# A change to a kernel

A Trainium2 kernel in raw Bass. Each change is traced through the code before it is run; then its result is given, and at the end why.

## The inputs

From the reference program:

~~~python
kernel_name = 'mk_flamingo_gated_d2_seqx_r4_80f387'
~~~

The reference program's inputs, by name, type and shape:

~~~text
x: float32 [8, 112, 512]
ctx_2048: float32 [8, 375, 512]
g_xattn: float32 [2]
g_ffn: float32 [2]
L0_xattn_decay: float32 []
L0_xattn_W_in: float32 [512, 512]
L0_xattn_b_in: float32 [512]
L0_xattn_W_out: float32 [512, 512]
L0_xattn_b_out: float32 [512]
L0_xattn_gamma: float32 [512]
L0_xattn_beta: float32 [512]
L0_ffn_router_w: float32 [32, 512]
L0_ffn_gate_w: float32 [32, 192, 512]
L0_ffn_up_w: float32 [32, 192, 512]
L0_ffn_down_w: float32 [32, 512, 192]
L1_xattn_W_fc: float32 [512, 512]
L1_xattn_b_fc: float32 [512]
L1_xattn_W_q: float32 [512, 512]
L1_xattn_b_q: float32 [512]
L1_xattn_W_k: float32 [512, 512]
L1_xattn_b_k: float32 [512]
L1_xattn_W_v: float32 [512, 512, 1, 1]
L1_xattn_b_v: float32 [512]
L1_ffn_w_router: float32 [2, 512]
L1_ffn_w_fc: float32 [2, 2048, 512]
L1_ffn_w_proj: float32 [2, 512, 2048]
~~~

## The kernel

This version passes the check below. Parts that the changes do not touch are left out, as marked.

~~~python
from contextlib import ExitStack
import numpy as np
import concourse.bass as bass
from concourse import mybir
F32 = mybir.dt.float32
BF16 = mybir.dt.bfloat16
I32 = mybir.dt.int32
U32 = mybir.dt.uint32
ACT = mybir.ActivationFunctionType
ALU = mybir.AluOpType
AX = mybir.AxisListType
B, S, T, D = 8, 112, 375, 512
N = B * S
P = 128
KD = D // P
E0, TOP, I0 = 32, 4, 192
E1, HID = 2, 2048
H, DG = 16, 32
TC = T // 3
UB = H // 2
GB = H // 4
EPS = 1e-5
SCALE = 1.0 / float(np.sqrt(DG))
NB0 = (N * TOP + E0 * (P - 1)) // P
NB0 += NB0 % 2
NP0 = NB0 // 2
NPL = E0 // 2
NB1 = (N + E1 * (P - 1)) // P
IH = I0 // 2
CH = 512
NCH = HID // CH
GU = KD * 2 * I0
# ... lines 33 to 35 left out
C_BIN, C_BFC, C_BQ, C_BK, C_GX, C_GF, C_DEC, C_PID = 0, 4, 8, 12, 16, 18, 20, 21
NCOL = 24
FILLS = (NB0 - E0) // 4 * 16
T_LAST, T_DONE = 62, 64
A_X = 0
A_K = A_X + B * D
A_V = A_K + B * KD * T
A_W = A_V + 3 * B * D
A_WFC, A_WQ, A_WK, A_WV = (A_W + i * KD * D for i in range(4))
A_SUP = A_WV + KD * D
A_C = A_SUP + KD * T
A_Z = A_C + 2 * KD * D
A_HT = A_Z + B * D
A_FREE = A_HT + KD * N
A_END = A_FREE + RW0
A_RING = [A_FREE, A_C, A_Z + 4 * D + 4 * I0 + 4 * P + 2 * D, A_V + 3 * (B - 2) * D]
A_CST = A_C + 3600
A_G0 = [a + i * D for a in (A_FREE, A_C) for i in range(4)]
A_BV = A_FREE + 4 * D
A_REF = A_WK
A_QT = A_C
A_CH = [A_W, A_K]
A_XT1 = A_K + RW1
A_Y1 = A_XT1 + NB1 * D
A_L1 = A_Y1 + NB1 * D
def build(nc, x_in, ctx_in, wfc_in, wq_in, wk_in, wv_in, win_in, wout_in, cols_in, gamma_in, beta_in,
          bout_in, bv_in, rw0_in, rw1_in, gu_in, dn_in, ch_in, ident_in, sel_in, iota_in, tri_in, ones_in, out):
    h0_dram = nc.dram_tensor("h0_rows", [N, D], F32, kind="Internal").ap()
    y0_dram = nc.dram_tensor("y0_slots", [NB0 * P, D], F32, kind="Internal").ap()
    h1_dram = nc.dram_tensor("h1_rows", [N, D], F32, kind="Internal").ap()
    y1_dram = nc.dram_tensor("y1_slots", [NB1 * P, D], F32, kind="Internal").ap()
    out_rows = out.rearrange("b s d -> s b d")
    with ExitStack() as ctx:
        def sb(name, shape, dt=F32):
            return ctx.enter_context(nc.sbuf_tensor(name, shape, dt))
        def sem(name):
            return ctx.enter_context(nc.semaphore(name))
        arena = sb("arena", [P, A_END])
        def at(off, words, parts=P):
            return arena[0:parts, off:off + words]
# ... lines 76 to 103 left out
        ident = sb("ident", [P, P])
# ... lines 105 to 110 left out
        veps = sb("veps", [S, B])
# ... lines 112 to 117 left out
        lidx = sb("lidx", [P, NB0 + 2], U32)
        slot_u = sb("slot_u", [S, B * TOP], U32)
        wt = sb("wt", [S, B * TOP])
        table = sb("table", [1, 96], I32)
        table2 = sb("table2", [1, 64], I32)
        idxb = sb("idxb", [P, 2], U32)
        nmx = sb("nmx", [S, 2, 2])
        psum_e = sb("psum_e", [S, 2, 4])
        rinv = sb("rinv", [S, 2, 4])
        ps = ctx.enter_context(nc.psum_tensor("ps", [P, 8, 512], F32))
        names = """ld_kv ld_wk ld_wv ld_ctx1 ld_ctx ld_x ld_sum ld_cst ld_small ld_bv gates_ready u_done kv_mm kv_ev
            ch_ready s1_mm s1_ready sum_mm sum_ready bc_mm y_added beta_ready bv_ready z_ready x_based veps_ready rstd_ready h_ready h_stored
            tr_mm tr_ev lg_mm lg_ev ediff_ready eexp_ready ready_m rank_mm ready_r list_mm list_ready dve_done
            pool_done w_ready x0_landed x1_landed t_mm t_ev u_mm silu_done h_mul h_mm h_ev d_mm y_ev y0_stored y1_stored
            w0_landed w1_landed w2_landed w3_landed gath0 gath1 gath2 gath3 gath4 gath5 gath6 gath7 comb_done
            ref_mm ref_ev rt_mm rt_add qk0_landed qk1_landed s_mm mx_ready e_done pt_mm pt_ev pv_mm o_ev f_mm o_done
            c0_landed c1_landed ln_done dve_seen t1_mm t1_ev u1_mm half_done l_done h1_mm h1_ev d1_mm y1_ev y1_done out_ready out_stored
            lidx_copied idx_seen zeros_ready bq_ready r0_landed r1_landed l1_idx pe_seen zero_ready filled summ_zeroed""".split()
        sems = {n: sem(n) for n in names}
        q = type("Sems", (), sems)
        block = ctx.enter_context(nc.Block())
        def dispatch_views(E, C, NB):
            pairs = B * C
            off = [A_Z]
            def take(words, parts=S):
                a = off[0]
                off[0] += words
                assert off[0] <= A_FREE
                return at(a, words, parts)
# ... lines 147 to 176 left out
        def pair(off, words, parts=P):
            return [at(off + i * words, words, parts) for i in range(2)]
# ... lines 179 to 186 left out
        A_AT = A_Z
# ... lines 188 to 190 left out
        A_VB = A_AT + 4 * T + 7 * S
        vb = [at(A_VB + i * 3 * D, 3 * D, TC).rearrange("p (c d) -> p c d", c=3) for i in range(2)]
        A_KB = A_VB + 6 * D
        kb = [at(A_KB + i * KD * T, KD * T).rearrange("p (k t) -> p k t", k=KD) for i in range(2)]
        A_QB = A_KB + 2 * KD * T
        qb = [at(A_QB + i * 2 * KD * S, 2 * KD * S).rearrange("p (k a s) -> p k a s", k=KD, a=2) for i in range(2)]
        assert A_QB + 4 * KD * S <= A_END
        refT = at(A_REF, KD * N).rearrange("p (k n) -> p k n", k=KD)
        qT = at(A_QT, KD * N).rearrange("p (k n) -> p k n", k=KD)
        xT1 = at(A_XT1, NB1 * D).rearrange("p (j k n) -> p j k n", j=NB1, k=KD)
        y1 = at(A_Y1, NB1 * D).rearrange("p (j d) -> p j d", j=NB1)
        hf = pair(A_L1, CH)
        lk = pair(A_L1 + 2 * CH, CH)
        aT = [a.rearrange("p (k n) -> p k n", k=KD) for a in pair(A_L1 + 4 * CH, CH)]
        xg1 = [at(A_L1 + 6 * CH + i * D, D) for i in range(2)]
        g1 = [at(A_RING[0] - 8 * D + i * D, D, S) for i in range(8)]
        assert A_L1 + 6 * CH + 2 * D <= A_W
        gx0, gx1, gf0, gf1 = (gates[0:S, i:i + 1] for i in range(4))
        def last_pair(eng):
            return eng.value_load(table[0:1, T_LAST:T_LAST + 1], min_val=NPL - 1, max_val=NP0 - 1)
        @block.sync
        def _(sp):
            def load(dst, src, s):
                sp.dma_start(dst, src).then_inc(s, 16)
            load(cols[:], cols_in, q.ld_kv)
            load(wfc, wfc_in.rearrange("p (k d) -> p k d", k=KD), q.ld_kv)
# ... lines 217 to 232 left out
            load(wq, wq_in.rearrange("p (k d) -> p k d", k=KD), q.ld_small)
            sp.wait_ge(q.zero_ready, 1)
            slots = y0_dram.rearrange("(j p) d -> p j d", p=P)
            zeros4 = zero_rows.rearrange("p (o d) -> p o d", o=1).to_broadcast([P, 4, D])
            for j in range(E0, NB0, 4):
                sp.dma_start(slots[:, j:j + 4], zeros4).then_inc(q.filled, 16)
            sp.wait_ge(q.sum_mm, 1)
            load(iota, iota_in[:, 0:P], q.ld_cst)
# ... lines 241 to 247 left out
            def load_expert(e, slot):
                dst = at(A_RING[slot], GU)
                sp.dma_start(dst, gu_in[bass.ds(e, 1)].rearrange("e p n -> (e p) n")).then_inc(landed[slot], 16)
                dst = at(A_RING[slot] + GU, 2 * D, IH)
                sp.dma_start(dst, dn_in[bass.ds(e, 1)].rearrange("e p n -> (e p) n")).then_inc(landed[slot], 16)
            load_expert(0, 0)
            load_expert(1, 1)
            load_expert(3, 3)
            sp.wait_ge(q.list_ready, 1)
            load_expert(2, 2)
            for e in range(NR0 - 1):
                sp.wait_ge(landed[e], 32)
                sp.sem_inc(q.w_ready, 1)
            def next_expert(e, slot, rounds):
                ahead = (slot + NR0 - 1) % NR0
                sp.wait_ge(landed[ahead], rounds)
                sp.sem_inc(q.w_ready, 1)
                done = sp.value_load(table[0:1, bass.ds(e + T_DONE, 1)], min_val=2, max_val=NB0 + 1)
                sp.wait_ge(q.d_mm, done)
                load_expert(e + NR0, slot)
# ... lines 268 to 270 left out
            for e in range((E0 - NR0) // NR0 * NR0, E0 - NR0):
                next_expert(e, e % NR0, 32 * ((e + NR0 - 1) // NR0 + 1))
            sp.wait_ge(landed[(E0 - 1) % NR0], 32 * ((E0 - 1) // NR0 + 1))
            sp.sem_inc(q.w_ready, 1)
            sp.wait_ge(q.d_mm, last_pair(sp) * 2 + 3)
            load(bv, bv_in, q.ld_bv)
            def load_chunk(c, slot, s):
                for a in range(4):
                    w = RW1 // 4
                    sp.dma_start(at(A_CH[slot] + a * w, w), ch_in[c, :, a * w:(a + 1) * w]).then_inc(s, 16)
            staged = (q.qk0_landed, q.qk1_landed)
            def stage_kv(b, par):
                s = staged[par]
                sp.dma_start(kb[par], ctxk[:, bass.ds(b, 1)].rearrange("p b k t -> p (b k) t")).then_inc(s, 16)
                sp.dma_start(vb[par], vals[:, bass.ds(b * 3, 3)]).then_inc(s, 16)
            def stage_q(b, par):
                s = staged[par]
                for h in range(4):
                    rows = slice(h * DG, (h + 1) * DG)
                    sp.dma_start(qb[par][rows, :, h % 2], qT[rows, :, bass.ds(b * S, S)]).then_inc(s, 16)
            sp.wait_ge(q.ref_mm, 8)
            sp.wait_ge(q.kv_ev, 11 * B)
            stage_kv(0, 0)
            stage_kv(1, 1)
            sp.wait_ge(q.ref_ev, 12)
            sp.wait_ge(q.zeros_ready, 1)
            stage_q(0, 0)
            stage_q(1, 1)
# ... lines 299 to 301 left out
            def store_normalized(b):
                sp.wait_ge(q.h_ready, b + (2 * B + 1))
                sp.dma_start(h1_dram[bass.ds(b * S, S), :], z1).then_inc(q.h_stored, 16)
            with sp.Fori(1, B // 2) as i:
                for par in range(2):
# ... lines 307 to 321 left out
            for j in range(NB1):
                sp.wait_ge(q.y1_ev, NB1 * (NCH - 1) + j + 1)
                sp.dma_start(y1_dram[j * P:(j + 1) * P, :], y1[:, j]).then_inc(q.y1_done, 16)
            for t in range(B):
                sp.wait_ge(q.out_ready, t + 1)
# ... lines 327 to 329 left out
        def _(pool):
            pool.memset(zero_rows, 0.0).then_inc(q.zero_ready, 1)
            pool.memset(summ, 0.0).then_inc(q.summ_zeroed, 1)
            pool.memset(mhalf[:], -0.5).then_inc(q.pool_done, 1)
            pool.wait_ge(q.pool_done, 1)
            def root(n):
                pool.wait_ge(q.veps_ready, n + 1)
                pool.tensor_tensor(rstd[:], veps[:], mhalf[:], ALU.pow).then_inc(q.rstd_ready, 1)
            root(0)
            pool.wait_ge(q.beta_ready, 1)
            for t in range(B):
                pool.tensor_tensor(x[:, t], x[:, t], beta, ALU.add).then_inc(q.x_based, 1)
            root(1)
            root(2)
            landed = (q.x0_landed, q.x1_landed)
            def token_column(j, par):
                pool.tensor_copy(idxb[:, par:par + 1], lidx[:, bass.ds(j, 1)]).then_inc(q.lidx_copied, 1)
            def gather(par, bufs, rows):
                pool.indirect_dma_start(out=bufs[par], out_offset=None, in_=rows,
                                        in_offset=bass.IndirectOffsetOnAxis(ap=idxb[:, par:par + 1], axis=0)
                                        ).then_inc(landed[par], 16)
            pool.wait_ge(q.list_ready, 1)
            pool.wait_ge(q.h_stored, 16 * B)
            for par in range(2):
                token_column(par, par)
                pool.wait_ge(q.lidx_copied, par + 1)
                gather(par, xg, h0_dram)
            def gather_pair(i):
                for par in range(2):
                    pool.wait_ge(q.t_mm, i * 2 + (par - 1))
                    token_column(i * 2 + par, par)
                    pool.wait_ge(q.lidx_copied, i * 2 + (par + 1))
                    pool.sem_inc(q.idx_seen, 1)
                    gather(par, xg, h0_dram)
# ... lines 364 to 375 left out
            for n in range(B * TOP):
                if n >= 8:
                    pool.wait_ge(q.comb_done, n - 7)
                pool.indirect_dma_start(out=g0[n % 8], out_offset=None, in_=y0_dram,
                                        in_offset=bass.IndirectOffsetOnAxis(ap=slot_u[:, n:n + 1], axis=0)
                                        ).then_inc(gath[n % 8], 16)
            root(3)
            pool.wait_ge(q.bv_ready, 1)
            for t in range(B):
                pool.tensor_tensor(x[:, t], x[:, t], bv, ALU.add).then_inc(q.x_based, 1)
            pool.wait_ge(q.x_based, 2 * B)
            pool.memset(at(A_QB, 4 * KD * S), 0.0).then_inc(q.zeros_ready, 1)
            with pool.Fori(0, B) as b:
                pool.wait_ge(q.veps_ready, b + 5)
                pool.tensor_tensor(rstd[:, 0:1], veps[:, 0:1], mhalf[:, 0:1], ALU.pow).then_inc(q.rstd_ready, 1)
            pool.wait_ge(q.list_ready, 2)
            pool.wait_ge(q.h_stored, 16 * 2 * B)
            for j in range(NB1):
                par = j % 2
                if j >= 2:
                    pool.wait_ge(q.t1_mm, j - 1)
                pool.tensor_copy(idxb[:, par:par + 1], lidx[:, j:j + 1]).then_inc(q.l1_idx, 1)
                pool.wait_ge(q.l1_idx, j + 1)
                pool.indirect_dma_start(out=xg1[par], out_offset=None, in_=h1_dram,
                                        in_offset=bass.IndirectOffsetOnAxis(ap=idxb[:, par:par + 1], axis=0)
                                        ).then_inc((q.r0_landed, q.r1_landed)[par], 16)
            pool.wait_ge(q.y1_done, 16 * NB1)
            for t in range(B):
                pool.indirect_dma_start(out=g1[t], out_offset=None, in_=y1_dram,
                                        in_offset=bass.IndirectOffsetOnAxis(ap=slot_u[:, t:t + 1], axis=0)
                                        ).then_inc(gath[t], 16)
        @block.scalar
        def _(act):
            act.wait_ge(q.ld_kv, 48)
            act.activation(gates[:, 4:5], cols[:, C_DEC:C_DEC + 1], ACT.Sigmoid).then_inc(q.gates_ready, 1)
# ... lines 411 to 434 left out
            d = disp0["m8"][:, :, 0:TOP]
            act.activation(wt[:].rearrange("p (b k) -> p b k", b=B), d, ACT.Exp).then_inc(q.eexp_ready, 1)
            kv(5)
            stored = (q.y0_stored, q.y1_stored)
            def silu(j, par):
                act.wait_ge(q.u_mm, j + 1)
                act.activation(sg[par], ps[:, 2 + par, 0:I0], ACT.Silu).then_inc(q.silu_done, 1)
            def y_out(j, par, i):
                act.wait_ge(q.d_mm, j + 2)
                if i is not None:
                    act.wait_ge(stored[par], i * 16)
                act.activation(yb[par], ps[:, 6 + par, :], ACT.Copy).then_inc(q.y_ev, 1)
                act.wait_ge(q.y_ev, j + 1)
                act.dma_start(y0_dram[bass.ds(j * P, P), :], yb[par]).then_inc(stored[par], 16)
            act.wait_ge(q.filled, FILLS)
            silu(0, 0)
            silu(1, 1)
# ... lines 452 to 454 left out
            def act_pair(i):
                for par in range(2):
                    silu(i * 2 + par, par)
                    y_out(i * 2 + (par - 2), par, i - 1)
# ... lines 459 to 466 left out
            with act.Fori(6, B) as b:
                kv(b)
            act.wait_ge(q.bq_ready, 1)
            for n in range(16):
                act.wait_ge(q.ref_mm, n + 1)
# ... lines 472 to 476 left out
            def exps(u, par, place):
                act.wait_ge(q.mx_ready, u + 1)
                for h in range(2):
                    ins = act.activation(prob[par][:, h], ps[0:S, 2 * par + h, 0:T], ACT.Exp,
                                         bias=nmx[:, par, h:h + 1],
                                         accum_out=psum_e[:, place // 2, place % 2 + 2 * h:place % 2 + 2 * h + 1])
                ins.then_inc(q.e_done, 1)
            def out_rows(u, grp, bank):
                act.wait_ge(q.pv_mm, u + 1)
                act.activation(oT, ps[:, bank, 0:S], ACT.Copy).then_inc(q.o_ev, 1)
            def exp_unit(u, n, grp, b=None):
                exps(u, n % 2, n % 4)
                if n % 2 == 0 and grp is not None:
                    out_rows(u - 1, grp, 6 + (n // 2 - 1) % 2)
                if n == 6 and b is not None:
                    turned_rows(b - 1, 7)
            def turned_rows(b, bank):
                act.wait_ge(q.tr_mm, b + (2 * B + 1))
                act.activation(hT1.rearrange("p k s -> p (k s)"), ps[:, bank, 0:KD * S], ACT.Copy).then_inc(q.tr_ev, 1)
# ... lines 496 to 503 left out
            act.activation(wt[:, 0:B], disp1["m8"][:, :, 0:1].rearrange("p b k -> p (b k)"), ACT.Exp
                           ).then_inc(q.eexp_ready, 1)
            def l1(c, j):
                s = c * NB1 + j
                act.wait_ge(q.u1_mm, s + 1)
                act.activation(hf[j % 2], ps[:, j % 2, :], ACT.Copy, scale=0.5).then_inc(q.half_done, 1)
            def l1_sq(s, par):
                act.wait_ge(q.h1_mm, s + 1)
                act.activation(aT[par].rearrange("p k n -> p (k n)"), ps[:, 2 + par, :], ACT.Square
                               ).then_inc(q.h1_ev, 1)
# ... lines 514 to 523 left out
        def _(pe):
# ... lines 525 to 570 left out
            def transposes(n, t):
                pe.wait_ge(q.h_ready, n * B + t + 1)
                for k in range(KD):
                    ins = pe.transpose(ps[:, 6 + t % 2, k * S:(k + 1) * S], z[:, t, k * P:(k + 1) * P], ident[0:S, 0:S])
                ins.then_inc(q.tr_mm, 1)
# ... lines 576 to 588 left out
            def ranks(n, v, E):
                pe.wait_ge(q.ready_m, n + 1)
                mm = v["m"].rearrange("p (b e) -> p b e", b=B)
                pe.matmul(ps[0:S, 6, 0:B * E], tri, v["m"], start=True, stop=False)
                for t in range(B - 1):
                    ins = pe.matmul(ps[0:S, 6, (t + 1) * E:B * E].rearrange("p (b e) -> p b e", e=E), ones_b[:, 0:S],
                                    mm[:, t:t + 1].to_broadcast([S, B - 1 - t, E]), start=False, stop=(t == B - 2))
                for t in range(B):
                    ins = pe.matmul(ps[:, 7, 0:E], ones_b, mm[:, t], start=(t == 0), stop=(t == B - 1))
                ins.then_inc(q.rank_mm, 1)
            def token_list(n, v, pairs, NB):
                pe.wait_ge(q.ready_r, n + 1)
                for c in range(pairs):
                    ins = pe.matmul(ps[:, 6, 0:2 * NB], v["rm"][:, c], v["q2"][:, c].rearrange("p a j -> p (a j)"),
                                    start=(c == 0), stop=(c == pairs - 1))
                ins.then_inc(q.list_mm, 1)
# ... lines 605 to 618 left out
            def blk_t(j, par, i):
                pe.wait_ge(landed[par], i * 16 + 16)
                if not isinstance(j, int) or j >= 2:
                    pe.wait_ge(q.t_ev, j - 1)
                for k in range(KD):
                    ins = pe.transpose(ps[:, par, k * P:(k + 1) * P], xg[par][:, k * P:(k + 1) * P], ident[:])
                ins.then_inc(q.t_mm, 1)
            pe.sem_inc(q.d_mm, 1)
            def blk_up(j, par, off):
                pe.wait_ge(q.t_ev, j + 1)
                if not isinstance(j, int) or j >= 2:
                    pe.wait_ge(q.h_mul, j - 1)
                for k in range(KD):
                    ins = pe.matmul(ps[:, 2 + par, 0:2 * I0], xT[par][:, k], ring[:, bass.ds(off + k * 2 * I0, 2 * I0)],
                                    start=(k == 0), stop=(k == KD - 1))
                ins.then_inc(q.u_mm, 1)
            def blk_h(j, par):
                pe.wait_ge(q.h_mul, j + 1)
                if not isinstance(j, int) or j >= 2:
                    pe.wait_ge(q.h_ev, j - 1)
                for k in range(2):
                    ins = pe.transpose(ps[0:IH, 4 + par, k * P:(k + 1) * P], hm[par][:, k * IH:(k + 1) * IH], ident[:])
                ins.then_inc(q.h_mm, 1)
            def blk_d(j, par, off, free=None):
                pe.wait_ge(q.h_ev, j + 1)
                if free is not None:
                    pe.wait_ge(q.y_ev, free)
                elif not isinstance(j, int) or j >= 2:
                    pe.wait_ge(q.y_ev, j - 1)
                for k in range(2):
                    ins = pe.matmul(ps[:, 6 + par, :], hmT[par][:, k], ring[0:IH, bass.ds(off + GU + k * D, D)],
                                    start=(k == 0), stop=(k == 1))
                ins.then_inc(q.d_mm, 1)
            def place(j):
                return pe.value_load(table2[0:1, bass.ds(j, 1)], min_val=min(A_RING), max_val=max(A_RING))
            def step(j, par, i, h=True, d=True):
                e = pe.value_load(table[0:1, bass.ds(j, 1)], min_val=0, max_val=E0 - 1)
                off = place(j)
                pe.wait_ge(q.w_ready, e + 1)
                blk_up(j, par, off)
                if h:
                    blk_h(j - 1, 1 - par)
                blk_t(j + 1, 1 - par, i + par)
                if d:
                    blk_d(j - 2, par, place(j - 2))
            pe.wait_ge(q.list_ready, 1)
            pe.wait_ge(q.kv_ev, 11 * 6)
            blk_t(0, 0, 0)
# ... lines 667 to 712 left out
            def scores(u, b2, par, n):
                if n == 0:
                    pe.wait_ge(landed_qk[par], b2 * 96 + 96)
                if not isinstance(u, int) or u >= 2:
                    pe.wait_ge(q.e_done, u - 1)
                for h in range(2):
                    g, rows = n // 2, slice(h * 2 * DG, (h + 1) * 2 * DG)
                    ins = pe.matmul(ps[0:S, 2 * (n % 2) + h, 0:T], qb[par][rows, g, n % 2], kb[par][rows, g],
                                    start=True, stop=True)
                ins.then_inc(q.s_mm, 1)
            def turn_probs(u, n):
                pe.wait_ge(q.e_done, u + 1)
                if not isinstance(u, int) or u >= 1:
                    pe.wait_ge(q.pt_ev, u)
                for i in range(6):
                    c, h = i // 2, i % 2
                    ins = pe.transpose(ps[0:TC, 4 + i // 3, (i % 3) * S:(i % 3 + 1) * S],
                                       prob[n % 2][:, h, c * TC:(c + 1) * TC], ident[0:S, 0:S])
                ins.then_inc(q.pt_mm, 1)
            def weigh(u, grp, par, n):
                pe.wait_ge(q.pt_ev, u + 1)
                if n % 2 == 0:
                    pe.wait_ge(q.o_done, grp + 1)
                bank = 6 + n // 2 % 2
                for h in range(2):
                    lo = (n % 2 + 2 * h) * DG
                    hd = n // 2 * 4 + n % 2 + 2 * h
                    for c in range(3):
                        ins = pe.matmul(ps[lo:lo + DG, bank, 0:S], vb[par][:, c, hd * DG:(hd + 1) * DG],
                                        pT[:, 2 * c + h], start=(c == 0), stop=(c == 2))
                ins.then_inc(q.pv_mm, 1)
            def turn_out(grp, n):
                pe.wait_ge(q.o_ev, grp + 1)
                pe.transpose(ps[0:S, 6 + n // 2 % 2, P:2 * P], oT, ident[:]).then_inc(q.f_mm, 1)
            def turn_rows(b):
                pe.wait_ge(q.h_ready, b + (2 * B + 1))
                for k in range(KD):
                    ins = pe.transpose(ps[:, 7, k * S:(k + 1) * S], z1[:, k * P:(k + 1) * P], ident[0:S, 0:S])
                ins.then_inc(q.tr_mm, 1)
            def router_rows(b):
                pe.wait_ge(q.tr_ev, b + (2 * B + 1))
                for k in range(KD):
                    ins = pe.matmul(ps[0:S, 6, 448:448 + E1], hT1[:, k], rw1[:, k * E1:(k + 1) * E1],
                                    start=(k == 0), stop=(k == KD - 1))
                ins.then_inc(q.lg_mm, 1)
# ... lines 758 to 788 left out
            with pe.Fori(1, B // 2 - 1) as i:
                att_pair(i)
            att_pair(B // 2 - 1, last=True)
            pe.wait_ge(q.o_done, GB * B + 2)
            turn_rows(B - 1)
            pe.wait_ge(q.lg_ev, 2 * B - 1)
            router_rows(B - 1)
            ranks(1, disp1, E1)
            token_list(1, disp1, B, NB1)
            for j in range(NB1):
                pe.wait_ge((q.r0_landed, q.r1_landed)[j % 2], 16 * (j // 2 + 1))
                if j >= 2:
                    pe.wait_ge(q.t1_ev, j - 1)
                if j == 0:
                    pe.wait_ge(q.list_ready, 2)
                for k in range(KD):
                    ins = pe.transpose(ps[:, 6 + j % 2, k * P:(k + 1) * P], xg1[j % 2][:, k * P:(k + 1) * P], ident[:])
                ins.then_inc(q.t1_mm, 1)
            pe.wait_ge(q.t1_ev, NB1)
            places = [pe.value_load(table[0:1, j:j + 1], min_val=0, max_val=E1 - 1) for j in range(NB1)]
            def up1(s, c, j):
                if j == 0:
                    pe.wait_ge(q.ch_ready, c + 1)
                if not isinstance(s, int) or s >= 2:
                    pe.wait_ge(q.l_done, s - 1)
                off = places[j] * (RW1 // E1) + chunk_base(c)
                for k in range(KD):
                    ins = pe.matmul(ps[:, j % 2, :], xT1[:, j, k], ring[:, bass.ds(off + k * CH, CH)],
                                    start=(k == 0), stop=(k == KD - 1))
                ins.then_inc(q.u1_mm, 1)
            def turn1(s, j):
                pe.wait_ge(q.l_done, s + 1)
                if not isinstance(s, int) or s >= 2:
                    pe.wait_ge(q.h1_ev, s - 1)
                for k in range(KD):
                    ins = pe.transpose(ps[:, 2 + j % 2, k * P:(k + 1) * P], lk[j % 2][:, k * P:(k + 1) * P], ident[:])
                ins.then_inc(q.h1_mm, 1)
            def down1(s, c, j):
                pe.wait_ge(q.h1_ev, s + 1)
                if not isinstance(s, int) or s >= 2:
                    pe.wait_ge(q.y1_ev, s - 1)
                off = places[j] * (RW1 // E1) + chunk_base(c) + KD * CH
                for k in range(KD):
                    ins = pe.matmul(ps[:, 4 + j % 2, :], aT[j % 2][:, k], ring[:, bass.ds(off + k * D, D)],
                                    start=(k == 0), stop=(k == KD - 1))
                ins.then_inc(q.d1_mm, 1)
            def chunk_base(c):
                return (c % 2) * (A_CH[1] - A_CH[0]) + A_CH[0]
            def chunk_steps(c, first=False):
                for j in range(NB1):
                    s = c * NB1 + j
                    up1(s, c, j)
                    if not first or j >= 1:
                        turn1(s - 1, (j - 1) % NB1)
                    if not first or j >= 2:
                        down1(s - 2, c if j >= 2 else c - 1, (j - 2) % NB1)
            chunk_steps(0, first=True)
            with pe.Fori(1, NCH) as c:
                chunk_steps(c)
            s = NCH * NB1
            turn1(s - 1, NB1 - 1)
            down1(s - 2, NCH - 1, NB1 - 2)
            down1(s - 1, NCH - 1, NB1 - 1)
        @block.vector
        def _(dve):
            count = [0]
            def chain(ins):
                count[0] += 1
                ins.then_inc(q.dve_done, 1)
                dve.wait_ge(q.dve_done, count[0])
            def layer_stats(rows):
                for t in range(B):
                    ins = dve.bn_stats(stats[:, t], rows[:, t])
                chain(ins)
                for t in range(B):
                    ins = dve.bn_aggr(mv[:, t], stats[:, t])
                chain(ins)
                dve.tensor_scalar(veps[:], mv[:, :, 1], EPS, None, ALU.add).then_inc(q.veps_ready, 1)
            def normalize(n, rows, s):
                dve.wait_ge(q.rstd_ready, n + 1)
                for t in range(B):
                    dve.tensor_scalar(z[:, t], rows[:, t], mv[:, t, 0:1], rstd[:, t:t + 1], ALU.subtract, ALU.mult
                                      ).then_inc(s, 1)
# ... lines 872 to 876 left out
            chain(dve.tensor_reduce(gates[:, 5:6], r_row, AX.X, ALU.add))
            dve.tensor_scalar(bq[:], cols[:, C_BQ:C_BQ + KD], SCALE, None, ALU.mult).then_inc(q.bq_ready, 1)
            chain(dve.tensor_scalar(bC[:], cols[:, C_BIN:C_BIN + KD], gates[:, 5:6], None, ALU.mult))
            def decayed(b):
                for k in range(KD):
                    n = b * KD + k
                    if n >= 2:
                        dve.wait_ge(q.u_done, n - 1)
                    dve.tensor_tensor_reduce(prod_rows[n % 2], ctxk[:, b, k], r_row, 1.0, 0.0, ALU.mult, ALU.add,
                                             uT[:, k, b:b + 1]).then_inc(q.u_done, 1)
# ... lines 887 to 902 left out
            dve.wait_ge(q.sum_mm, 1)
            dve.wait_ge(q.summ_zeroed, 1)
            dve.scalar_tensor_tensor(out=summ[0:B], in0=ps[0:B, 7, :], scalar=1.0 / T, in1=bout, op0=ALU.mult, op1=ALU.add
                                     ).then_inc(q.sum_ready, 1)
            for t in range(B):
                dve.wait_ge(q.bc_mm, t + 1)
                dve.wait_ge(q.z_ready, t + 1)
                dve.tensor_tensor(z[:, t], z[:, t], ps[0:S, 6 + t % 2, :], ALU.add).then_inc(q.y_added, 1)
            dve.wait_ge(q.y_added, B)
            layer_stats(z)
# ... lines 913 to 924 left out
            def turned(n, t):
                dve.wait_ge(q.tr_mm, n * B + t + 1)
                dve.tensor_copy(hT[:, :, t * S:(t + 1) * S],
                                ps[:, 6 + t % 2, 0:KD * S].rearrange("p (k s) -> p k s", k=KD)).then_inc(q.tr_ev, 1)
            def logits(n, m, E, lg):
                for t in range(B + 1):
                    if t < B:
                        turned(n, t)
                    if t >= 1:
                        u = t - 1
                        dve.wait_ge(q.lg_mm, m * B + u + 1)
                        dve.tensor_copy(lg[:, u], ps[0:S, 6 + u % 2, 448:448 + E]).then_inc(q.lg_ev, 1)
                dve.wait_ge(q.lg_ev, (m + 1) * B)
            def sort(n, v, E, C, NB):
                pairs = B * C
                oh = v["oh"].rearrange("p (c e) -> p c e", e=E)
                dve.wait_ge(q.rank_mm, n + 1)
                chain(dve.tensor_scalar(v["cnti"], ps[:, 7, 0:E], float(P - 1), None, ALU.add))
                chain(dve.memset(v["ones"], 1.0))
                chain(dve.tensor_scalar(v["cnti"], v["cnti"], 7, None, ALU.logical_shift_right))
                chain(dve.tensor_copy(v["nb"], v["cnti"]))
                if n == 0:
                    chain(dve.tensor_scalar(v["nb"], v["nb"], 1.0, None, ALU.max))
# ... lines 948 to 988 left out
                qf = v["qf"].rearrange("p (c o) -> p c o", o=1)
                io = iota[0:S].rearrange("p (o r) -> p o r", o=1)
                dve.tensor_tensor(v["rm"], io.to_broadcast([S, pairs, P]), rf.to_broadcast([S, pairs, P]), ALU.is_equal)
                chain(dve.tensor_tensor(v["qm"], io[:, :, 0:NB].to_broadcast([S, pairs, NB]),
                                        qf.to_broadcast([S, pairs, NB]), ALU.is_equal))
                tn = tile_no.rearrange("p (c o) -> p c o", o=1 if C == TOP else TOP)[:, :, 0:1]
                dve.tensor_tensor(v["q2"][:, :, 0], v["qm"], tn.to_broadcast([S, pairs, NB]), ALU.mult)
                dve.tensor_scalar(v["q2"][:, :, 1], v["qm"], cols[0:S, C_PID:C_PID + 1], None, ALU.mult
                                  ).then_inc(q.ready_r, 1)
                dve.wait_ge(q.list_mm, n + 1)
                chain(dve.tensor_scalar(v["la"], ps[:, 6, 0:NB], float(S), None, ALU.mult))
                dve.tensor_tensor(lidx[:, 0:NB], v["la"], ps[:, 6, NB:2 * NB], ALU.add).then_inc(q.list_ready, 1)
            dve.memset(lidx[:, NB0:NB0 + 2], 0)
            v = disp0
            dve.wait_ge(q.filled, FILLS)
            logits(0, 0, E0, lg0)
            dve.wait_ge(q.h_stored, 16 * B)
            for t in range(B):
                ins = dve.max(v["m8"][:, t], lg0[:, t])
# ... lines 1008 to 1015 left out
                              ALU.subtract).then_inc(q.ediff_ready, 1)
            dve.wait_ge(q.ld_cst, 64)
            oh = v["oh"].rearrange("p (c e) -> p c e", e=E0)
            chain(dve.tensor_tensor(oh, iota[0:S, 0:E0].rearrange("p (o e) -> p o e", o=1).to_broadcast([S, B * TOP, E0]),
                                    v["idf"].rearrange("p (c o) -> p c o", o=1).to_broadcast([S, B * TOP, E0]),
                                    ALU.is_equal))
            chain(dve.tensor_reduce(v["slot"].rearrange("p (b e) -> p b e", b=B),
                                    v["oh"].rearrange("p (b k e) -> p b e k", b=B, k=TOP), AX.X, ALU.add))
            dve.tensor_copy(v["m"], v["slot"]).then_inc(q.ready_m, 1)
            dve.wait_ge(q.eexp_ready, 1)
            wt3 = wt[:].rearrange("p (b k) -> p b k", b=B)
            chain(dve.tensor_reduce(veps[:], wt3, AX.X, ALU.add))
            chain(dve.reciprocal(veps[:], veps[:]))
            chain(dve.tensor_scalar(veps[:], veps[:], gf0, None, ALU.mult))
            chain(dve.tensor_tensor(wt3, wt3, veps[:].rearrange("p (b o) -> p b o", o=1).to_broadcast([S, B, TOP]),
                                    ALU.mult))
            sort(0, v, E0, TOP, NB0)
            def t_ev(j, par):
                dve.wait_ge(q.t_mm, j + 1)
                dve.tensor_copy(xT[par].rearrange("p k n -> p (k n)"), ps[:, par, :]).then_inc(q.t_ev, 1)
            def mul(j, par):
                dve.wait_ge(q.silu_done, j + 1)
                dve.tensor_tensor(hm[par], sg[par], ps[:, 2 + par, I0:2 * I0], ALU.mult).then_inc(q.h_mul, 1)
            def h_ev(j, par):
                dve.wait_ge(q.h_mm, j + 1)
                dve.tensor_copy(hmT[par].rearrange("p k n -> p (k n)"), ps[0:IH, 4 + par, 0:2 * P]).then_inc(q.h_ev, 1)
# ... lines 1042 to 1047 left out
            def dve_pair(i):
                for par in range(2):
                    j = i * 2 + par
                    h_ev(j - 1, 1 - par)
                    mul(j, par)
                    t_ev(j + 1, 1 - par)
# ... lines 1054 to 1061 left out
            for k in range(B * TOP):
                t = k // TOP
                dve.wait_ge(gath[k % 8], 16 * (k // 8 + 1))
                if k % TOP:
                    dve.wait_ge(q.comb_done, k)
                dve.scalar_tensor_tensor(out=x[:, t], in0=g0[k % 8], scalar=wt[:, k:k + 1], in1=x[:, t],
                                         op0=ALU.mult, op1=ALU.add).then_inc(q.comb_done, 1)
            dve.wait_ge(q.comb_done, B * TOP)
            layer_stats(x)
            dve.wait_ge(q.rstd_ready, 4)
# ... lines 1072 to 1079 left out
            for t in range(B):
                dve.wait_ge(q.rt_mm, t + 1)
                dve.scalar_tensor_tensor(out=x[:, t], in0=ps[0:S, 4 + t % 2, :], scalar=gx1, in1=x[:, t],
                                         op0=ALU.mult, op1=ALU.add).then_inc(q.rt_add, 1)
            dve.wait_ge(q.rt_add, B)
            base = count[0]
            def row_max(u, par):
                dve.wait_ge(q.s_mm, u + 1)
                dve.tensor_reduce(nmx[:, par], ps[0:S, 2 * par:2 * par + 2, 0:T], AX.X, ALU.max, negate=True
                                  ).then_inc(q.mx_ready, 1)
            def probs_out(u):
                dve.wait_ge(q.pt_mm, u + 1)
                dve.tensor_copy(pT.rearrange("p (a i) s -> p a (i s)", a=2), ps[0:TC, 4:6, 0:3 * S]
                                ).then_inc(q.pt_ev, 1)
            def out_add(grp, b, m):
                par = m // 2 % 2
                dve.reciprocal(rinv[:, par], psum_e[:, par]).then_inc(q.dve_done, 1)
                dve.wait_ge(q.dve_done, grp + (base + 1))
                dve.wait_ge(q.f_mm, grp + 1)
                for h in range(4):
                    lo = (m // 2 * 4 + h) * DG
                    xs = x[:, bass.ds(b, 1), lo:lo + DG].rearrange("p b d -> p (b d)")
                    ins = dve.scalar_tensor_tensor(out=xs, in0=ps[0:S, 6 + par, P + h * DG:P + (h + 1) * DG],
                                                   scalar=rinv[:, par, h:h + 1], in1=xs, op0=ALU.mult, op1=ALU.add)
                ins.then_inc(q.o_done, 1)
            def row_stats(b):
                dve.wait_ge(q.o_done, b * GB + (GB + 2))
                xb = x[:, bass.ds(b, 1)].rearrange("p b d -> p (b d)")
                dve.bn_stats(stats[:, 0], xb).then_inc(q.ln_done, 1)
            def row_var(b):
                dve.wait_ge(q.ln_done, b * 2 + 1)
                dve.sem_inc(q.dve_seen, 1)
                dve.bn_aggr(mv[:, 0], stats[:, 0]).then_inc(q.ln_done, 1)
                dve.wait_ge(q.ln_done, b * 2 + 2)
                dve.tensor_scalar(veps[:, 0:1], mv[:, 0, 1:2], EPS, None, ALU.add).then_inc(q.veps_ready, 1)
            def row_norm(b):
                dve.wait_ge(q.rstd_ready, b + 5)
                dve.wait_ge(q.h_stored, b * 16 + 16 * B)
                dve.wait_ge(q.tr_mm, b + 2 * B)
                xb = x[:, bass.ds(b, 1)].rearrange("p b d -> p (b d)")
                dve.tensor_scalar(z1, xb, mv[:, 0, 0:1], rstd[:, 0:1], ALU.subtract, ALU.mult).then_inc(q.h_ready, 1)
            def row_logits(b):
                dve.wait_ge(q.lg_mm, b + (B + 1))
                dve.tensor_copy(lg1[:, bass.ds(b, 1)].rearrange("p b e -> p (b e)"), ps[0:S, 6, 448:448 + E1]
                                ).then_inc(q.lg_ev, 1)
            def att_batch(b, last=False, route=True):
                steps = {0: row_stats, 1: row_var, 3: row_norm, 7: row_logits} if route else {}
                for m in range(UB):
                    u = b * UB + m
                    if not (last and m >= UB - 2):
                        row_max(u + 2, m % 2)
                    if not (last and m == UB - 1):
                        probs_out(u + 1)
                    if m in steps:
                        steps[m](b - 1)
                    if m % 2:
                        out_add(b * GB + m // 2, b, m)
# ... lines 1137 to 1156 left out
            chain(dve.tensor_scalar(v["rf"], v["sk"], -1.0, None, ALU.mult))
            m8 = v["m8"][:, :, 0:1]
            dve.tensor_tensor(m8, diff, v["rf"].rearrange("p (b o) -> p b o", o=1), ALU.min).then_inc(q.ediff_ready, 1)
            dve.wait_ge(q.eexp_ready, 2)
            w1 = wt[:, 0:B]
            chain(dve.tensor_scalar(w1, w1, 1.0, None, ALU.add))
            chain(dve.reciprocal(w1, w1))
            chain(dve.tensor_scalar(w1, w1, gf1, None, ALU.mult))
            sort(1, v, E1, 1, NB1)
            for j in range(NB1):
                dve.wait_ge(q.t1_mm, j + 1)
                dve.tensor_copy(xT1[:, j].rearrange("p k n -> p (k n)"), ps[:, 6 + j % 2, :]).then_inc(q.t1_ev, 1)
            def leak(s, par):
                dve.wait_ge(q.half_done, s + 1)
                dve.tensor_tensor(lk[par], hf[par], ps[:, par, :], ALU.max).then_inc(q.l_done, 1)
            def y_acc(s, j, first):
                dve.wait_ge(q.d1_mm, s + 1)
                if first:
                    dve.tensor_copy(y1[:, j], ps[:, 4 + j % 2, :]).then_inc(q.y1_ev, 1)
                else:
                    dve.tensor_tensor(y1[:, j], y1[:, j], ps[:, 4 + j % 2, :], ALU.add).then_inc(q.y1_ev, 1)
            for j in range(NB1):
                leak(j, j % 2)
                if j >= 2:
                    y_acc(j - 2, j - 2, True)
            for j in range(NB1):
                leak(NB1 + j, j % 2)
                y_acc(NB1 + j - 2, (j - 2) % NB1, j < 2)
            with dve.Fori(2, NCH) as c:
                for j in range(NB1):
                    leak(c * NB1 + j, j % 2)
                    y_acc(c * NB1 + (j - 2), (j - 2) % NB1, False)
            y_acc(NCH * NB1 - 2, NB1 - 2, False)
            y_acc(NCH * NB1 - 1, NB1 - 1, False)
            for t in range(B):
                dve.wait_ge(gath[t], 16 * (B * TOP // 8 + 1))
                dve.scalar_tensor_tensor(out=x[:, t], in0=g1[t], scalar=wt[:, t:t + 1], in1=x[:, t],
                                         op0=ALU.mult, op1=ALU.add).then_inc(q.out_ready, 1)
def kernel(x, ctx_2048, g_xattn, g_ffn, L0_xattn_decay, L0_xattn_W_in, L0_xattn_b_in, L0_xattn_W_out,
           L0_xattn_b_out, L0_xattn_gamma, L0_xattn_beta, L0_ffn_router_w, L0_ffn_gate_w, L0_ffn_up_w,
           L0_ffn_down_w, L1_xattn_W_fc, L1_xattn_b_fc, L1_xattn_W_q, L1_xattn_b_q, L1_xattn_W_k, L1_xattn_b_k,
           L1_xattn_W_v, L1_xattn_b_v, L1_ffn_w_router, L1_ffn_w_fc, L1_ffn_w_proj):
    import ml_dtypes
    from concourse import bacc
    from concourse.bass_utils import run_bass_kernel_spmd
    def split_rows(a):
        k = a.shape[0] // P
        return a.reshape(k, P, -1).transpose(1, 0, 2).reshape(P, -1)
    def across(a, parts):
        return np.broadcast_to(np.asarray(a).reshape(1, -1), (parts, np.asarray(a).size))
    f = {n: np.asarray(a) for n, a in dict(
        x=x, ctx=ctx_2048, win=L0_xattn_W_in, wout=L0_xattn_W_out, wfc=L1_xattn_W_fc, wq=L1_xattn_W_q,
        wk=L1_xattn_W_k, wv=np.asarray(L1_xattn_W_v).reshape(D, D), r0=L0_ffn_router_w, r1=L1_ffn_w_router,
        gate=L0_ffn_gate_w, up=L0_ffn_up_w, down=L0_ffn_down_w, fc=L1_ffn_w_fc, proj=L1_ffn_w_proj).items()}
    cols = np.zeros((P, NCOL), np.float32)
    for at, b in ((C_BIN, L0_xattn_b_in), (C_BFC, L1_xattn_b_fc), (C_BQ, L1_xattn_b_q), (C_BK, L1_xattn_b_k)):
        cols[:, at:at + KD] = np.asarray(b).reshape(KD, P).T
    cols[:, C_GX:C_GX + 2] = across(g_xattn, P)
    cols[:, C_GF:C_GF + 2] = across(g_ffn, P)
    cols[:, C_DEC:C_DEC + 1] = across(L0_xattn_decay, P)
    cols[:, C_PID] = np.arange(P)
    gu = np.concatenate([f["gate"], f["up"]], axis=1)
    gu = gu.transpose(0, 2, 1).reshape(E0, KD, P, 2 * I0).transpose(0, 2, 1, 3).reshape(E0, P, GU)
    dn = f["down"].transpose(0, 2, 1).reshape(E0, 2, IH, D).transpose(0, 2, 1, 3).reshape(E0, IH, 2 * D)
    fc = f["fc"].reshape(E1, NCH, CH, KD, P).transpose(1, 4, 0, 3, 2).reshape(NCH, P, E1, KD * CH)
    pj = f["proj"].reshape(E1, D, NCH, CH // P, P).transpose(2, 4, 0, 3, 1).reshape(NCH, P, E1, KD * CH)
    ch = np.concatenate([fc, pj], axis=3).reshape(NCH, P, RW1)
    sel = np.zeros((P, B, S), np.float32)
    sel[np.arange(B), np.arange(B)] = 1
    iota = np.zeros((P, P + B * TOP), np.float32)
    iota[:, :P] = np.arange(P)
    iota[:, P:] = np.repeat(np.arange(B), TOP)
    arrays = dict(
        x=f["x"].transpose(1, 0, 2).reshape(S, B * D),
        ctx=f["ctx"][:, ::-1].transpose(0, 2, 1).reshape(B, KD, P, T).transpose(0, 2, 1, 3).reshape(B, P, KD * T),
        wfc=split_rows(f["wfc"].T), wq=split_rows(f["wq"].T), wk=split_rows(f["wk"].T), wv=split_rows(f["wv"].T),
        win=split_rows(f["win"].T), wout=split_rows(f["wout"].T), cols=cols,
        gamma=across(L0_xattn_gamma, S), beta=across(L0_xattn_beta, S), bout=across(L0_xattn_b_out, B),
        bv=across(L1_xattn_b_v, S), rw0=split_rows(f["r0"].T), rw1=split_rows(f["r1"].T), gu=gu, dn=dn, ch=ch,
        ident=np.eye(P, dtype=np.float32), sel=sel.reshape(P, B * S), iota=iota,
        tri=np.triu(np.ones((S, S)), 1).astype(ml_dtypes.bfloat16), ones=np.ones((S, P), ml_dtypes.bfloat16))
    nc = bacc.Bacc("TRN2", target_bir_lowering=False, num_devices=1)
    arrays = {"in_" + n: np.ascontiguousarray(a) for n, a in arrays.items()}
    args = [nc.dram_tensor(n, a.shape, mybir.dt.from_np(a.dtype), kind="ExternalInput").ap()
            for n, a in arrays.items()]
    out = nc.dram_tensor("out", (B, S, D), F32, kind="ExternalOutput").ap()
    build(nc, *args, out)
    r = run_bass_kernel_spmd(nc, [arrays], core_ids=[0])
    return r.results[0]["out"]
~~~

## The check

Each version is built for the chip and then run in the instruction-level simulator with its race detector on. The run must end, and the outputs must be finite and agree with the reference within bounds. A version can fail by a data race, a semaphore race, a deadlock, NaN or inf, wrong values, a read of memory that it has not written, or a refusal by the build. The simulator fills memory that was never written with NaN and refuses most reads of bytes that still belong to an earlier tile.

## Change 1, to the kernel above

~~~diff
--- before.py
+++ after.py
@@ -132,7 +132,7 @@
             w0_landed w1_landed w2_landed w3_landed gath0 gath1 gath2 gath3 gath4 gath5 gath6 gath7 comb_done
             ref_mm ref_ev rt_mm rt_add qk0_landed qk1_landed s_mm mx_ready e_done pt_mm pt_ev pv_mm o_ev f_mm o_done
             c0_landed c1_landed ln_done dve_seen t1_mm t1_ev u1_mm half_done l_done h1_mm h1_ev d1_mm y1_ev y1_done out_ready out_stored
-            lidx_copied idx_seen zeros_ready bq_ready r0_landed r1_landed l1_idx pe_seen zero_ready filled summ_zeroed""".split()
+            lidx_copied idx_seen zeros_ready bq_ready pe_seen zero_ready filled summ_zeroed""".split()
         sems = {n: sem(n) for n in names}
         q = type("Sems", (), sems)
         block = ctx.enter_context(nc.Block())
@@ -202,9 +202,9 @@
         hf = pair(A_L1, CH)
         lk = pair(A_L1 + 2 * CH, CH)
         aT = [a.rearrange("p (k n) -> p k n", k=KD) for a in pair(A_L1 + 4 * CH, CH)]
-        xg1 = [at(A_L1 + 6 * CH + i * D, D) for i in range(2)]
+        xg1 = [y1[:, j] for j in range(NB1)]
         g1 = [at(A_RING[0] - 8 * D + i * D, D, S) for i in range(8)]
-        assert A_L1 + 6 * CH + 2 * D <= A_W
+        assert A_L1 + 6 * CH <= A_W
         gx0, gx1, gf0, gf1 = (gates[0:S, i:i + 1] for i in range(4))
         def last_pair(eng):
             return eng.value_load(table[0:1, T_LAST:T_LAST + 1], min_val=NPL - 1, max_val=NP0 - 1)
@@ -391,14 +391,9 @@
             pool.wait_ge(q.list_ready, 2)
             pool.wait_ge(q.h_stored, 16 * 2 * B)
             for j in range(NB1):
-                par = j % 2
-                if j >= 2:
-                    pool.wait_ge(q.t1_mm, j - 1)
-                pool.tensor_copy(idxb[:, par:par + 1], lidx[:, j:j + 1]).then_inc(q.l1_idx, 1)
-                pool.wait_ge(q.l1_idx, j + 1)
-                pool.indirect_dma_start(out=xg1[par], out_offset=None, in_=h1_dram,
-                                        in_offset=bass.IndirectOffsetOnAxis(ap=idxb[:, par:par + 1], axis=0)
-                                        ).then_inc((q.r0_landed, q.r1_landed)[par], 16)
+                pool.indirect_dma_start(out=xg1[j], out_offset=None, in_=h1_dram,
+                                        in_offset=bass.IndirectOffsetOnAxis(ap=lidx[:, j:j + 1], axis=0)
+                                        ).then_inc(gath[j], 16)
             pool.wait_ge(q.y1_done, 16 * NB1)
             for t in range(B):
                 pool.indirect_dma_start(out=g1[t], out_offset=None, in_=y1_dram,
@@ -795,17 +790,16 @@
             router_rows(B - 1)
             ranks(1, disp1, E1)
             token_list(1, disp1, B, NB1)
-            for j in range(NB1):
-                pe.wait_ge((q.r0_landed, q.r1_landed)[j % 2], 16 * (j // 2 + 1))
+            pe.wait_ge(q.list_ready, 2)
+            def block_rows(j):
+                pe.wait_ge((q.gath0, q.gath1, q.gath2, q.gath3, q.gath4, q.gath5, q.gath6, q.gath7)[j],
+                           16 * (B * TOP // 8 + 1))
                 if j >= 2:
                     pe.wait_ge(q.t1_ev, j - 1)
-                if j == 0:
-                    pe.wait_ge(q.list_ready, 2)
                 for k in range(KD):
-                    ins = pe.transpose(ps[:, 6 + j % 2, k * P:(k + 1) * P], xg1[j % 2][:, k * P:(k + 1) * P], ident[:])
+                    ins = pe.transpose(ps[:, 6 + j % 2, k * P:(k + 1) * P], xg1[j][:, k * P:(k + 1) * P], ident[:])
                 ins.then_inc(q.t1_mm, 1)
-            pe.wait_ge(q.t1_ev, NB1)
-            places = [pe.value_load(table[0:1, j:j + 1], min_val=0, max_val=E1 - 1) for j in range(NB1)]
+            places = []
             def up1(s, c, j):
                 if j == 0:
                     pe.wait_ge(q.ch_ready, c + 1)
@@ -837,11 +831,18 @@
             def chunk_steps(c, first=False):
                 for j in range(NB1):
                     s = c * NB1 + j
+                    if first:
+                        pe.wait_ge(q.t1_ev, j + 1)
+                        places.append(pe.value_load(table[0:1, j:j + 1], min_val=0, max_val=E1 - 1))
                     up1(s, c, j)
+                    if first and j + 2 < NB1:
+                        block_rows(j + 2)
                     if not first or j >= 1:
                         turn1(s - 1, (j - 1) % NB1)
                     if not first or j >= 2:
                         down1(s - 2, c if j >= 2 else c - 1, (j - 2) % NB1)
+            block_rows(0)
+            block_rows(1)
             chunk_steps(0, first=True)
             with pe.Fori(1, NCH) as c:
                 chunk_steps(c)
@@ -935,7 +936,7 @@
                         dve.wait_ge(q.lg_mm, m * B + u + 1)
                         dve.tensor_copy(lg[:, u], ps[0:S, 6 + u % 2, 448:448 + E]).then_inc(q.lg_ev, 1)
                 dve.wait_ge(q.lg_ev, (m + 1) * B)
-            def sort(n, v, E, C, NB):
+            def sort(n, v, E, C, NB, meanwhile=None):
                 pairs = B * C
                 oh = v["oh"].rearrange("p (c e) -> p c e", e=E)
                 dve.wait_ge(q.rank_mm, n + 1)
@@ -995,6 +996,8 @@
                 dve.tensor_tensor(v["q2"][:, :, 0], v["qm"], tn.to_broadcast([S, pairs, NB]), ALU.mult)
                 dve.tensor_scalar(v["q2"][:, :, 1], v["qm"], cols[0:S, C_PID:C_PID + 1], None, ALU.mult
                                   ).then_inc(q.ready_r, 1)
+                if meanwhile:
+                    meanwhile()
                 dve.wait_ge(q.list_mm, n + 1)
                 chain(dve.tensor_scalar(v["la"], ps[:, 6, 0:NB], float(S), None, ALU.mult))
                 dve.tensor_tensor(lidx[:, 0:NB], v["la"], ps[:, 6, NB:2 * NB], ALU.add).then_inc(q.list_ready, 1)
@@ -1022,14 +1025,15 @@
             chain(dve.tensor_reduce(v["slot"].rearrange("p (b e) -> p b e", b=B),
                                     v["oh"].rearrange("p (b k e) -> p b e k", b=B, k=TOP), AX.X, ALU.add))
             dve.tensor_copy(v["m"], v["slot"]).then_inc(q.ready_m, 1)
-            dve.wait_ge(q.eexp_ready, 1)
-            wt3 = wt[:].rearrange("p (b k) -> p b k", b=B)
-            chain(dve.tensor_reduce(veps[:], wt3, AX.X, ALU.add))
-            chain(dve.reciprocal(veps[:], veps[:]))
-            chain(dve.tensor_scalar(veps[:], veps[:], gf0, None, ALU.mult))
-            chain(dve.tensor_tensor(wt3, wt3, veps[:].rearrange("p (b o) -> p b o", o=1).to_broadcast([S, B, TOP]),
-                                    ALU.mult))
-            sort(0, v, E0, TOP, NB0)
+            def choice_weights():
+                dve.wait_ge(q.eexp_ready, 1)
+                wt3 = wt[:].rearrange("p (b k) -> p b k", b=B)
+                chain(dve.tensor_reduce(veps[:], wt3, AX.X, ALU.add))
+                chain(dve.reciprocal(veps[:], veps[:]))
+                chain(dve.tensor_scalar(veps[:], veps[:], gf0, None, ALU.mult))
+                chain(dve.tensor_tensor(wt3, wt3, veps[:].rearrange("p (b o) -> p b o", o=1).to_broadcast([S, B, TOP]),
+                                        ALU.mult))
+            sort(0, v, E0, TOP, NB0, meanwhile=choice_weights)
             def t_ev(j, par):
                 dve.wait_ge(q.t_mm, j + 1)
                 dve.tensor_copy(xT[par].rearrange("p k n -> p (k n)"), ps[:, par, :]).then_inc(q.t_ev, 1)
@@ -1163,7 +1167,7 @@
             chain(dve.reciprocal(w1, w1))
             chain(dve.tensor_scalar(w1, w1, gf1, None, ALU.mult))
             sort(1, v, E1, 1, NB1)
-            for j in range(NB1):
+            def rows_out(j):
                 dve.wait_ge(q.t1_mm, j + 1)
                 dve.tensor_copy(xT1[:, j].rearrange("p k n -> p (k n)"), ps[:, 6 + j % 2, :]).then_inc(q.t1_ev, 1)
             def leak(s, par):
@@ -1175,7 +1179,11 @@
                     dve.tensor_copy(y1[:, j], ps[:, 4 + j % 2, :]).then_inc(q.y1_ev, 1)
                 else:
                     dve.tensor_tensor(y1[:, j], y1[:, j], ps[:, 4 + j % 2, :], ALU.add).then_inc(q.y1_ev, 1)
+            rows_out(0)
+            rows_out(1)
             for j in range(NB1):
+                if j + 2 < NB1:
+                    rows_out(j + 2)
                 leak(j, j % 2)
                 if j >= 2:
                     y_acc(j - 2, j - 2, True)
@@ -1189,7 +1197,7 @@
             y_acc(NCH * NB1 - 2, NB1 - 2, False)
             y_acc(NCH * NB1 - 1, NB1 - 1, False)
             for t in range(B):
-                dve.wait_ge(gath[t], 16 * (B * TOP // 8 + 1))
+                dve.wait_ge(gath[t], 16 * (B * TOP // 8 + 2))
                 dve.scalar_tensor_tensor(out=x[:, t], in0=g1[t], scalar=wt[:, t:t + 1], in1=x[:, t],
                                          op0=ALU.mult, op1=ALU.add).then_inc(q.out_ready, 1)
 def kernel(x, ctx_2048, g_xattn, g_ffn, L0_xattn_decay, L0_xattn_W_in, L0_xattn_b_in, L0_xattn_W_out,
~~~

### Trace

1. The diff, hunk by hunk.
 - Names: `r0_landed`, `r1_landed` and `l1_idx` go.
 - Views: `xg1` becomes eight views `y1[:, j]`; the assert shrinks.
 - Pool, layer 1: eight gathers indexed by `lidx[:, j:j+1]`, into `xg1[j]`, incrementing `gath[j]`; the `t1_mm` wait, `idxb` copy and `l1_idx` wait go.
 - PE: `list_ready` wait first; `block_rows(j)` on banks 6 and 7; `places` filled one at a time.
 - `chunk_steps(0)`: interleaves the `t1_ev` wait, table load, `up1` and `block_rows(j+2)`.
 - `sort`: a `meanwhile` hook before the `list_mm` wait.
 - DVE, layer 0: the `wt` normalization (`eexp_ready`, `veps`) moves into that hook.
 - DVE, layer 1: `rows_out` is interleaved with `leak`.
 - Final combine: the wait becomes `16 * (B * TOP // 8 + 2)`.

2. Sizes. N = 896. NB1 = (896 + 254) // 128 = 8, so `gath[j]` has one semaphore per block. The host arrays give RW1 = 2 * (2048 + 2048) = 8192. A_K = 4096, A_XT1 = 12288, A_Y1 = 16384 and A_L1 = 20480. A_V = 4096 + 12000 = 16096, and A_W = 16096 + 12288 = 28384. The new assert reads 20480 + 3072 = 23552 <= 28384, which holds.

3. Who owns 16384..20480 when the gathers land? These are words of `vals` for batches 0 to 2 (16096..20704). Their last printed reader is the `stage_kv` DMA. Pool waits `q.h_stored, 16 * 2 * B` = 256, meaning batch 7 is stored. That follows `h_ready`, which follows the attention of batch 7, and PE waits `landed_qk[par]` at each batch. The staging reads are therefore complete. Chunk slots cover 4096..12288 and 28384..36576. `hf`, `lk` and `aT` cover 20480..23552. Apart from the gathers and `y_acc`, no printed writer shares the bytes.

4. Does accumulation overwrite gathered rows too soon? `y_acc(s, j, True)` writes `y1[:, j]` after `d1_mm` j+1. On PE, block j's transposes precede `up1(j)` and `down1(j)`, and DVE has already passed `t1_mm` j+1 in `rows_out(j)`. For j = 0 the write comes in DVE trip 2; for j = 6 and 7 it comes in the second pass with `j < 2`. Transpose read and gather write both precede it.

5. `gath` counts. Layer 0 issues 32 gathers, four per semaphore, to 64. The new gather takes each to 80, and PE waits 16 * (4 + 1) = 80. The final gather takes each to 96, and DVE waits 16 * 6 = 96. Could the fifth increment meet DVE's wait for 64? Pool issues it after `list_ready` 2, which DVE raises after finishing the combine. Could the sixth meet PE's wait for 80? Pool first waits `y1_done` 128, downstream of every down product and hence of every PE wait on `gath`. Only one DMA is in flight per semaphore, as the Trainium skill's DMA page asks (two DMAs sharing a semaphore can satisfy a wait early). No ambiguous wait remains.

6. Index operand. `lidx` is U32 and [P, NB0+2]. A one-column slice used directly has the same form as `slot_u[:, n:n+1]`, which is an existing index operand. DVE's add writes `lidx[:, 0:NB]` and carries the `list_ready` increment, and Pool waits for 2. Nothing printed rewrites `lidx` later. The removed `t1_mm` wait protected a two-buffer ring; with eight separate targets there is no buffer or index to recycle.

7. PSUM banks 6 and 7. `token_list(1)` leaves data in bank 6 that DVE reads for `la` and for the `lidx` add. PE waits `list_ready` 2 before `block_rows(0)`, so both reads are over. Bank 7's counts were read by `cnti`, earlier in `sort`. `block_rows(j)` for j >= 2 waits `t1_ev` j-1, meaning `rows_out(j-2)` is out of the same bank. Banks 0 to 5 now serve `up1`, `turn1` and `down1` while 6 and 7 are in use, so they are disjoint. Their attention readers finished behind `e_done`, `pt_ev` and the router chain. The Trainium skill's PSUM page makes any two engines in one bank and quadrant a collision; these waits keep them apart.

8. Deadlock, first trips. PE: block 0, block 1, `t1_ev` 1, `up1(0)`, block 2 (needs `t1_ev` 1). DVE: `rows_out(0)`, `rows_out(1)`, `rows_out(2)` (needs `t1_mm` 3), `leak(0)`. PE at j = 1: `t1_ev` 2, `up1(1)`, block 3 (needs `t1_ev` 2), `turn1(0)` (needs `l_done` 1). DVE reaches `leak(0)` after block 2, which PE issued before that wait. This proceeds.

9. Middle trip, j = 4. PE: `t1_ev` 5 (`rows_out(4)`, DVE trip 2), `up1(4)` needs `l_done` 3 (`leak(2)`), block 6 needs `t1_ev` 5, `turn1(3)` needs `l_done` 4, `down1(2)` needs `h1_ev` 3 and `y1_ev` 1. DVE trip 4: `rows_out(6)` needs block 6, then `leak(4)`, then `y_acc(2)` needing `down1(2)`. Its earlier trips supply everything PE needs before block 6. At j = 6 and 7 neither side has a block to turn. `t1_ev` 7 and 8 come from DVE trips 4 and 5. All counts match at 8, and there is no cycle.

10. `places`. `table` is read after `list_ready` 2, as layer 0 reads it after `list_ready` 1. Entry j is appended immediately before `up1(.., j)`, and `down1` at trip j uses (j-2) % 8, already present. The dynamic loop starts with all eight. The number of live registers is the same as before. `xT1[:, j]` is read after `t1_ev` j+1.

11. The moved weights. Can `eexp_ready` 1 still arrive? ACT's Exp formerly finished before `sort(0)` began, so it does not depend on the sort. PE's `token_list(0)` needs only `ready_r`, issued before the hook. Every moved operation is chained, so the DVE read-after-write waits stay. The final chained multiply into `wt` precedes the combine. `root(3)` reads `veps` only after the later `layer_stats(x)`. `base = count[0]` is taken later and includes the same number of chains.

12. What did the old `eexp_ready` wait also order? ACT reads `disp0["m8"]` and writes `wt`; formerly both preceded `sort`'s writes. Now `sort(0)` overlaps the Exp. Does `sort` write `m8`, `wt` or `veps`? The printed `sort` lines write `cnti`, `ones`, `nb`, `rm`, `qm`, `q2`, `la` and `lidx`, none under those names. Whether `dispatch_views` overlays any of them on `m8` is left out, as are about forty lines of `sort`. The visible `take` is a sequential allocator over 7680 words. No printed line shows an overlap, and the question stays open.

13. The remaining hidden lines are unchanged: ACT's layer-1 loop and the chunk loads. ACT's `l1` waits `u1_mm` s+1, and `up1(s)` waits `l_done` s-1, so `hf` stays protected in the faster start. `y1_dram` stores wait the last-chunk `y1_ev` counts, untouched.

14. Weighing. No fault follows from the printed lines. The riskiest new access is the gather into `y1[:, j]`: it is closed before by `pool.wait_ge(q.h_stored, 16 * 2 * B)` and after by `dve.wait_ge(q.t1_mm, j + 1)` ahead of `y_acc`. The residual risk is a data race over `m8` through an unseen alias. The forecast is a pass.

Verdict before the run: it passes the check (chance of passing: 82 in 100).

### Result

The version passed the check.

## Why change 1 passed

A near version failed with a semaphore race:

~~~text
SemaphoreRace: PE (I-4245) waits for semaphore $204 r0_landed >= 16, which can be met by Pool (I-775) (incremented it to 16) and also by Pool (I-793) (incremented it to 64): on hardware the wait may pass after either.
~~~

From that version to this one (the hunks that bear on the fault; 3 others are left out):

~~~diff
--- before.py
+++ after.py
@@ -133,5 +133,5 @@
             ref_mm ref_ev rt_mm rt_add qk0_landed qk1_landed s_mm mx_ready e_done pt_mm pt_ev pv_mm o_ev f_mm o_done
             c0_landed c1_landed ln_done dve_seen t1_mm t1_ev u1_mm half_done l_done h1_mm h1_ev d1_mm y1_ev y1_done out_ready out_stored
-            lidx_copied idx_seen zeros_ready bq_ready r0_landed r1_landed pe_seen zero_ready filled summ_zeroed""".split()
+            lidx_copied idx_seen zeros_ready bq_ready pe_seen zero_ready filled summ_zeroed""".split()
         sems = {n: sem(n) for n in names}
         q = type("Sems", (), sems)
@@ -394,5 +394,5 @@
                 pool.indirect_dma_start(out=xg1[j], out_offset=None, in_=h1_dram,
                                         in_offset=bass.IndirectOffsetOnAxis(ap=lidx[:, j:j + 1], axis=0)
-                                        ).then_inc((q.r0_landed, q.r1_landed)[j % 2], 16)
+                                        ).then_inc(gath[j], 16)
             pool.wait_ge(q.y1_done, 16 * NB1)
             for t in range(B):
@@ -793,5 +793,6 @@
             pe.wait_ge(q.list_ready, 2)
             def block_rows(j):
-                pe.wait_ge((q.r0_landed, q.r1_landed)[j % 2], 16 * (j // 2 + 1))
+                pe.wait_ge((q.gath0, q.gath1, q.gath2, q.gath3, q.gath4, q.gath5, q.gath6, q.gath7)[j],
+                           16 * (B * TOP // 8 + 1))
                 if j >= 2:
                     pe.wait_ge(q.t1_ev, j - 1)
@@ -1194,5 +1198,5 @@
             y_acc(NCH * NB1 - 1, NB1 - 1, False)
             for t in range(B):
-                dve.wait_ge(gath[t], 16 * (B * TOP // 8 + 1))
+                dve.wait_ge(gath[t], 16 * (B * TOP // 8 + 2))
                 dve.scalar_tensor_tensor(out=x[:, t], in0=g1[t], scalar=wt[:, t:t + 1], in1=x[:, t],
                                          op0=ALU.mult, op1=ALU.add).then_inc(q.out_ready, 1)
~~~

In layer 1 all eight Pool gathers can be in flight at once, because `pool.wait_ge(q.t1_mm, j - 1)` was removed. The easiest break is a completion wait that cannot tell one gather from another.

The near version kept `(q.r0_landed, q.r1_landed)[j % 2]`, so blocks 0, 2, 4 and 6 raised one semaphore to 16, 32, 48 and 64. Its message says the PE wait for `r0_landed >= 16` can be met by Pool's increment to 16 and also by the one to 64. These are likely the gathers of blocks 0 and 6. In the kernel before the change, the `t1_mm` wait held gather j until block j-2 had been turned, so one gather at a time was in flight per semaphore.

This version uses `.then_inc(gath[j], 16)`, one semaphore per block. Layer 0 leaves each at 64, this gather makes 80, and PE waits for `16 * (B * TOP // 8 + 1)` = 80. The last gather makes 96 and waits behind `pool.wait_ge(q.y1_done, 16 * NB1)`; DVE waits for 96.

The message states the rule. The Trainium skill's DMA page gives the chip's reason: each transfer finishes on up to 16 engines independently, so two in flight on one semaphore can satisfy a wait early.

The trace in hindsight. The forecast was right. Step 5 decided it: 64, 80 and 96 recount correctly, with one DMA in flight per `gath` semaphore. Steps 3 and 4 close the reuse of `y1`, step 7 closes banks 6 and 7, and steps 8 and 9 close the cycle question. Step 12 rested on left-out lines of `sort` and `dispatch_views`. The pass settles for the simulator that moving the weights into the hook caused no reported race over `m8`; a chip was not run.

To carry over. When a wait that throttled DMAs into a small ring is removed because each now has its own buffer, count how many can be in flight on each completion semaphore, and when semaphores are reused, recount every later wait on them.
